# A change to a kernel

A Trainium2 kernel in raw Bass. Each change is traced through the code before it is run; then its result is given, and at the end why.

## The inputs

From the reference program:

~~~python
kernel_name = 'mk_gnn_ffn_d1_gnn_r32_30d5a1'
~~~

The reference program's inputs, by name, type and shape:

~~~text
x: float32 [3125, 256]
src: int32 [53125]
dst: int32 [53125]
edge_weight: float32 [53125]
L0_gnn_W1: float32 [256, 256]
L0_gnn_b1: float32 [256]
L0_gnn_W2: float32 [256, 256]
L0_gnn_b2: float32 [256]
L0_ffn_attention_mask: float32 [8, 1, 1, 128]
L0_ffn_wr: float32 [256, 1]
L0_ffn_br: float32 [1]
L0_ffn_w1: float32 [256, 1024]
L0_ffn_b1: float32 [1024]
L0_ffn_w2: float32 [1024, 256]
L0_ffn_b2: float32 [256]
~~~

## The kernel

This version passes the check below. Parts that the changes do not touch are left out, as marked.

~~~python
import concourse.bass as bass
from concourse import mybir
from contextlib import ExitStack
P = 128
N = 3125
D = 256
E = 53125
H = 1024
NB = -(-N // P)
NP = NB * P
KEEP = max(1, int(0.5 * N)) - 1
QT = -(-KEEP // P)
NCH = 5
TC = 84
assert NCH * TC * P >= E and TC % 12 == 0 and TC % 2 == 0
STEPS = TC + NB - 1
assert STEPS % 12 == 0 and STEPS <= P and TC < P
RING = TC // 2
U = 12
HG = U // 2
NS = 6
NG = TC // U
SG = STEPS // U
BG = 3
assert SG == 3 * BG and NG == 2 * BG + 1
EPS = 1e-5
BIG = 3.0e38
XP = 5
XB = NB // XP
def build(nc, x, src, dst, w_edge, W1, b1, W2, b2, wr, br, fw1, fb1, fw2, fb2, out):
# ... lines 31 to 33 left out
    ALU = mybir.AluOpType
    ACT = mybir.ActivationFunctionType
    AX = mybir.AxisListType
    DVE = [mybir.EngineType.DVE]
    PE = [mybir.EngineType.PE]
    ctx = ExitStack()
    with ctx:
        def sb(name, shape, dt=f32):
            return ctx.enter_context(nc.sbuf_tensor(name, shape, dt))
        def sem(name):
            return ctx.enter_context(nc.semaphore(name))
        ego_rows = nc.dram_tensor("ego_rows", [NP, D], f32, kind="Internal").ap()
        xn2_rows = nc.dram_tensor("xn2_rows", [NP, D], f32, kind="Internal").ap()
        base_rows = nc.dram_tensor("base_rows", [NP, D], f32, kind="Internal").ap()
        X = sb("X", [P, NB, D])
        EGO = sb("EGO", [P, NB, D])
        SIDE = sb("SIDE", [P, NB + 1, D])
        ROWS = sb("ROWS", [P, RING * D])
        EDGE_SRC = sb("EDGE_SRC", [P, NCH * TC], i32)
        EDGE_DST = sb("EDGE_DST", [P, NCH * TC], i32)
        EDGE_W = sb("EDGE_W", [P, NCH * TC])
        OH = sb("OH", [P, NB * TC], bf16)
        CNT = sb("CNT", [P, NB * TC])
        IOTA = sb("IOTA", [P, (NB + 1) * P])
        IDENT = sb("IDENT", [P, P])
        LOWER = sb("LOWER", [P, P])
        BELOW = sb("BELOW", [P, P])
        ONES = sb("ONES", [P, P])
        ONESB = sb("ONESB", [P, P], bf16)
        ZEROB = sb("ZEROB", [P, NB], bf16)
        PIDX = sb("PIDX", [P, 1])
        W1S = sb("W1S", [P, 2, D])
        W2S = sb("W2S", [P, 2, D])
        BROW = sb("BROW", [3, 3, D])
        BREST = sb("BREST", [3, 3, D])
        BHI = sb("BHI", [3, 3, D], bf16)
        BPART = sb("BPART", [3, 3, D], bf16)
        FW1 = sb("FW1", [P, 2, H])
        FB1 = sb("FB1", [P, H // P])
        WRB = sb("WRB", [P, D])
        BRB = sb("BRB", [P, 1])
        BLK = sb("BLK", [P, TC], i32)
        POSF = sb("POSF", [P, TC])
        POSI = sb("POSI", [P, TC], i32)
        QR = sb("QR", [P, 2, TC], i32)
        QRF = sb("QRF", [P, 2, TC])
        KEYF = sb("KEYF", [P, TC])
        CX = sb("CX", [P, NB + 1])
        NCNT = sb("NCNT", [P, NB])
        BASE = sb("BASE", [P, NB])
        SM_I = sb("SM_I", [P, 4, NB + 1], i32)
        SM_F = sb("SM_F", [P, 8, NB + 1])
        STEPV = sb("STEPV", [P, 8])
        TAB = sb("TAB", [1, 2, STEPS], i32)
        TABP = sb("TABP", [1, 2, STEPS], i32)
        OHQ = sb("OHQ", [P, 2, HG, TC], bf16)
        PSEL = sb("PSEL", [P, U, P])
        PVAL = sb("PVAL", [P, U, 2 * TC])
        SKEY = sb("SKEY", [P, TC], i32)
        SHI = sb("SHI", [P, TC], i32)
        SDST = sb("SDST", [P, 2, TC], i32)
        SSRC = sb("SSRC", [P, 2, TC])
        SW = sb("SW", [P, 2, TC])
        SEL = sb("SEL", [P, 4, P])
        STAT = sb("STAT", [P, NB, 6])
        MV = sb("MV", [P, NB, 2])
        RS = sb("RS", [P, 4, NB])
        WT = sb("WT", [P, NB])
        perm_ps = ctx.enter_context(nc.psum_tensor("perm_ps", [P, 512], f32))
        step_ps = [ctx.enter_context(nc.psum_tensor(f"step_ps{i}", [P, 512], f32)) for i in range(2)]
        small_ps = ctx.enter_context(nc.psum_tensor("small_ps", [P, 512], f32))
        wide_ps = [ctx.enter_context(nc.psum_tensor(f"wide_ps{i}", [P, 512], f32)) for i in range(4)]
        def step_out(k):
            return (*step_ps, *wide_ps[0:2])[k % 4][:, 0:D]
# ... lines 108 to 115 left out
        s_pe_seen = sem("s_pe_seen")
# ... lines 117 to 120 left out
        s_mixT_mm = sem("s_mixT_mm")
        s_mixT = sem("s_mixT")
        s_ego_dram = sem("s_ego_dram")
        s_dve = sem("s_dve")
# ... lines 125 to 139 left out
        s_added = sem("s_added")
        s_mixs = sem("s_mixs")
        s_mixp = sem("s_mixp")
        s_gnn = sem("s_gnn")
        s_relu = sem("s_relu")
        s_leak = sem("s_leak")
        s_x2 = sem("s_x2")
        s_var2 = sem("s_var2")
        s_std2 = sem("s_std2")
        s_xn2 = sem("s_xn2")
        s_sum2 = sem("s_sum2")
        s_tok_dram = sem("s_tok_dram")
        s_base_dram = sem("s_base_dram")
        s_wt = sem("s_wt")
        s_wrow_mm = sem("s_wrow_mm")
        s_wrow = sem("s_wrow")
        s_ties = sem("s_ties")
        s_beats = sem("s_beats")
# ... lines 158 to 172 left out
        XN2 = EGO
        BASE2 = SIDE[:, 0:NB, :]
        FW2 = CNT[:, 0:H // P * D].rearrange("p (k n) -> p k n", k=H // P)
        XFLAT = X[:, :, :].rearrange("p b d -> p (b d)")
        WROW = XFLAT[:, 0:NP]
        BEATS = ROWS[:, 0:NP].bitcast(bf16).rearrange("p (k n) -> p k n", k=2)
        KSEL = ROWS[:, NP:2 * NP].rearrange("p (b m) -> p b m", b=NB)
        KVAL = ROWS[:, 2 * NP:2 * NP + NB * 2 * QT].rearrange("p (b k q) -> p b k q", b=NB, k=2)
        KOH = ROWS[:, 2 * NP + NB * 2 * QT:2 * NP + NB * 3 * QT].rearrange("p (b q) -> p b q", b=NB)
        TOK = ROWS[:, 0:8 * D]
        TOKT = ROWS[:, 8 * D:16 * D]
        HT = ROWS[:, 16 * D:32 * D].rearrange("p (k n) -> p k n", k=H // P)
        TBASE = ROWS[:, 32 * D:40 * D]
        YOUT = XFLAT[:, 0:8 * D]
        MIX = ROWS[:, 0:8 * D].rearrange("p (k m d) -> p k m d", k=4, m=2)
        MIXT = ROWS[:, 8 * D:12 * D].rearrange("p (k a n) -> p k a n", k=2, a=4)
        RELU = ROWS[:, 12 * D:16 * D].rearrange("p (k d) -> p k d", k=2)
        SCR = ROWS[:, 16 * D:(16 + XB) * D]
        CMPT = sb("CMPT", [P, 2, P])
        NODE = sb("NODE", [P, NB])
        LATER = sb("LATER", [P, NB])
        BEATEN = sb("BEATEN", [P, NB])
        SLOT = sb("SLOT", [P, QT])
        KEPT = sb("KEPT", [P, QT], i32)
        KEPTO = sb("KEPTO", [P, QT], i32)
        KEPTW = sb("KEPTW", [P, QT])
        KF = sb("KF", [P, 3, NB])
        KI = sb("KI", [P, 3, NB], i32)
        KQR = sb("KQR", [P, 2, NB])
        GROUPS = [list(range(q, min(q + 4, QT))) for q in range(0, QT, 4)]
        block = ctx.enter_context(nc.Block())
        @block.sync
        def _(sp):
            xv = x.rearrange("(b p) d -> p b d", p=P)
            sp.dma_start(EDGE_SRC[:, :], src).then_inc(s_edges, 16)
            sp.dma_start(EDGE_DST[:, :], dst).then_inc(s_edges, 16)
            sp.dma_start(EDGE_W[:, :], w_edge).then_inc(s_edges, 16)
            for i in range(XP):
                sp.dma_start(X[:, i * XB:(i + 1) * XB, :], xv[:, i * XB:(i + 1) * XB, :]).then_inc(s_xin[i], 16)
            sp.dma_start(W1S[:, :, :], W1.rearrange("(k p) n -> p k n", p=P)).then_inc(s_wts, 16)
            sp.dma_start(W2S[:, :, :], W2.rearrange("(k p) n -> p k n", p=P)).then_inc(s_wts, 16)
            sp.dma_start(BROW[:, 0, :], bass.AP(tensor=b1.tensor, offset=0, ap=[[0, 3], [1, D]])).then_inc(s_wts, 16)
            sp.dma_start(BROW[:, 1, :], bass.AP(tensor=b2.tensor, offset=0, ap=[[0, 3], [1, D]])).then_inc(s_wts, 16)
            sp.dma_start(BROW[:, 2, :], bass.AP(tensor=fb2.tensor, offset=0, ap=[[0, 3], [1, D]])).then_inc(s_wts, 16)
            sp.dma_start(FW1[:, :, :], fw1.rearrange("(k p) n -> p k n", p=P)).then_inc(s_wts, 16)
            sp.dma_start(FB1[:, :], fb1).then_inc(s_wts, 16)
            sp.dma_start(WRB[:, :], bass.AP(tensor=wr.tensor, offset=0, ap=[[0, P], [1, D]])).then_inc(s_wts, 16)
            sp.dma_start(BRB[:, :], bass.AP(tensor=br.tensor, offset=0, ap=[[0, P], [1, 1]])).then_inc(s_wts, 16)
            ev = ego_rows.rearrange("(b p) d -> p b d", p=P)
            for i in range(XP):
                sp.wait_ge(s_ego, i + 1)
                sp.dma_start(ev[:, i * XB:(i + 1) * XB, :], EGO[:, i * XB:(i + 1) * XB, :]).then_inc(s_ego_dram, 16)
            sp.wait_ge(s_tab, NCH)
            sp.dma_start(FW2, fw2.rearrange("(k p) n -> p k n", p=P)).then_inc(s_fw2, 16)
            nv = xn2_rows.rearrange("(b p) d -> p b d", p=P)
            ov = out.rearrange("(b p) d -> p b d", p=P)
            bv = base_rows.rearrange("(b p) d -> p b d", p=P)
            for i in range(XP):
                part = slice(i * XB, (i + 1) * XB)
                sp.wait_ge(s_xn2, i + 1)
                sp.dma_start(nv[:, part, :], XN2[:, part, :]).then_inc(s_tok_dram, 16)
                sp.wait_ge(s_sum2, i + 1)
                sp.dma_start(bv[:, part, :], BASE2[:, part, :]).then_inc(s_tok_dram, 16)
                sp.dma_start(ov[:, part, :], BASE2[:, part, :]).then_inc(s_base_dram, 16)
            sp.wait_ge(s_ego_dram, 16 * XP)
            sp.wait_ge(s_tok_dram, 32 * XP)
            sp.wait_ge(s_base_dram, 16 * XP)
            sp.wait_ge(s_out, 16 * QT)
        def mix_sum(pool, b, k):
            pool.tensor_tensor(MIX[:, k, 0, :], EGO[:, bass.ds(b, 1), :].rearrange("p a d -> p (a d)"),
                               SIDE[:, bass.ds(b, 1), :].rearrange("p a d -> p (a d)"), ALU.add).then_inc(s_mixs, 1)
        @block.gpsimd
        def _(pool):
            pool.iota(IOTA[:, 0:P], pattern=[[1, P]], base=0, channel_multiplier=0,
                      allow_small_or_imprecise_dtypes=True).then_inc(s_const, 1)
            pool.iota(PIDX[:, :], pattern=[[0, 1]], base=0, channel_multiplier=1,
                      allow_small_or_imprecise_dtypes=True).then_inc(s_const, 1)
            pool.iota(NODE[:, :], pattern=[[P, NB]], base=0, channel_multiplier=1,
                      allow_small_or_imprecise_dtypes=True).then_inc(s_const, 1)
            pool.iota(LATER[:, :], pattern=[[-P, NB]], base=NP - P, channel_multiplier=0,
                      allow_small_or_imprecise_dtypes=True).then_inc(s_const, 1)
            pool.iota(SLOT[:, :], pattern=[[P, QT]], base=0, channel_multiplier=1,
                      allow_small_or_imprecise_dtypes=True).then_inc(s_const, 1)
            pool.memset(IDENT[:, :], 0.0).then_inc(s_pool, 1)
            pool.memset(ONES[:, :], 1.0).then_inc(s_pool, 1)
            pool.wait_ge(s_pool, 2)
            pool.affine_select(out=IDENT[:, :], in_=IDENT[:, :], compare_op=ALU.not_equal, fill=1.0,
                               base=0, pattern=[[-1, P]], channel_multiplier=1).then_inc(s_const, 1)
            pool.affine_select(out=LOWER[:, :], in_=ONES[:, :], compare_op=ALU.is_gt, fill=0.0,
                               base=0, pattern=[[1, P]], channel_multiplier=-1).then_inc(s_const, 1)
            pool.affine_select(out=BELOW[:, :], in_=ONES[:, :], compare_op=ALU.is_gt, fill=0.0,
                               base=0, pattern=[[-1, P]], channel_multiplier=1).then_inc(s_const, 1)
            pool.iota(IOTA[:, P:(NB + 1) * P], pattern=[[1, NB * P]], base=P, channel_multiplier=0,
                      allow_small_or_imprecise_dtypes=True).then_inc(s_late_const, 1)
            pool.memset(SIDE[:, :, :], 0.0).then_inc(s_late_const, 1)
            def gathers(c, par, first=False):
# ... lines 269 to 289 left out
            for k in range(2):
                pool.tensor_copy(BHI[:, :, :], rest[:, :, :]).then_inc(s_bias, 1)
                pool.wait_ge(s_bias, 3 * k + 1)
                pool.tensor_tensor(BHI[:, :, :], BHI[:, :, :], BELOW[0:3, k:k + 1].unsqueeze(2).to_broadcast([3, 3, D]),
                                   ALU.mult).then_inc(s_bias, 1)
                pool.wait_ge(s_bias, 3 * k + 2)
                pool.tensor_tensor(BREST[:, :, :], rest[:, :, :], BHI[:, :, :], ALU.subtract).then_inc(s_bias, 1)
                pool.wait_ge(s_bias, 3 * k + 3)
                rest = BREST
            pool.tensor_copy(BPART[:, :, :], BREST[:, :, :]).then_inc(s_bias, 1)
            pool.wait_ge(s_added, NCH * STEPS)
            for b in range(4):
                mix_sum(pool, b, b)
            with pool.Fori(1, NB // 4) as i:
                for k in range(4):
                    pool.wait_ge(s_mixT_mm, i * 4 + k - 3)
                    mix_sum(pool, i * 4 + k, k)
            pool.wait_ge(s_mixT_mm, NB - 4)
            mix_sum(pool, NB - 1, 0)
            with pool.Fori(0, XP) as i:
                pool.wait_ge(s_xn2, i + 1)
                pool.tensor_tensor(BASE2[:, bass.ds(i * XB, XB), :], X[:, bass.ds(i * XB, XB), :],
                                   XN2[:, bass.ds(i * XB, XB), :], ALU.add).then_inc(s_sum2, 1)
            def store_kept(q):
                pool.wait_ge(s_y, q + 1)
                pool.indirect_dma_start(
                    out=out, out_offset=bass.IndirectOffsetOnAxis(ap=KEPTO[:, q:q + 1], axis=0),
                    in_=YOUT[:, (q % 8) * D:(q % 8 + 1) * D], in_offset=None,
                    bounds_check=NP - 1, oob_is_err=False).then_inc(s_out, 16)
            pool.wait_ge(s_kept, 1)
            pool.wait_ge(s_tok_dram, 32 * XP)
            pool.wait_ge(s_base_dram, 16 * XP)
# ... lines 322 to 344 left out
        def _(act):
# ... lines 346 to 376 left out
            def copy_mix(b, k, first=False):
                act.wait_ge(s_mixT_mm, b + 1)
                if not first:
                    act.wait_ge(s_gnn, b - 1)
                act.activation(MIXT[:, k % 2, :, :].rearrange("p a n -> p (a n)"), step_ps[k % 2][:, :],
                               ACT.Copy).then_inc(s_mixT, 1)
            def relus(b, k, first=False):
                act.wait_ge(s_gnn, b + 1)
                if not first:
                    act.wait_ge(s_x2, b - 1)
                act.activation(RELU[:, k % 2, :], wide_ps[k % 2][:, :], ACT.Copy, scale=0.01).then_inc(s_relu, 1)
            copy_mix(0, 0, True)
            for b in range(4):
                copy_mix(b + 1, b + 1, b < 1)
                relus(b, b, b < 2)
# ... lines 392 to 395 left out
            relus(NB - 1, 0)
            act.wait_ge(s_var2, 1)
            act.activation(RS[:, 1, :], RS[:, 0, :], ACT.Sqrt).then_inc(s_std2, 1)
            act.wait_ge(s_sum2, XP)
            for i in range(-(-NB // 4)):
                n = min(4, NB - 4 * i)
                act.wait_ge(s_wrow_mm, i + 1)
                act.activation(WROW[:, i * 512:i * 512 + n * P], wide_ps[i % 4][:, 0:n * P], ACT.Copy).then_inc(s_wrow, 1)
            pair = 0
            for g, tiles in enumerate(GROUPS):
# ... lines 406 to 423 left out
        def _(dve):
            chain = {"base": 0, "n": 0}
            def link(ins):
                chain["n"] += 1
                ins.then_inc(s_dve, 1)
                dve.wait_ge(s_dve, chain["base"] + chain["n"])
            def rsqrt_newton(v, s, y, t):
                link(nc.vector.reciprocal(y, s))
                link(nc.vector.tensor_tensor(t, y, y, ALU.mult))
                link(nc.vector.tensor_tensor(t, t, v, ALU.mult))
                link(nc.vector.tensor_scalar(t, t, -0.5, 1.5, ALU.mult, ALU.add))
                link(nc.vector.tensor_tensor(y, y, t, ALU.mult))
# ... lines 436 to 486 left out
            def destination_tiles(c, g, h):
                dve.wait_ge(s_perm, (c * NG + g) * 2 + h - 1)
                if h:
                    dve.wait_ge(s_pval, (c + 1) * NG + g)
                nc.vector.tensor_tensor(OHQ[:, h, :, :], IOTA[:, 0:TC].unsqueeze(1).to_broadcast([P, HG, TC]),
                                        QRF[:, 0, bass.ds(g * U + h * HG, HG)].unsqueeze(2).to_broadcast([P, HG, TC]),
                                        ALU.is_equal).then_inc(s_ohq, 1)
            def key_values(c, g):
                n = (c * NG + g) * 2 + 1
                dve.wait_ge(s_ohq, n + 1)
                dve.wait_ge(s_perm_used, (n - 1) * HG + 1)
                nc.vector.tensor_tensor(PVAL[:, HG:U, 0:TC], OHQ[:, 1, :, :],
                                        KEYF[:, bass.ds(g * U + HG, HG)].unsqueeze(2).to_broadcast([P, HG, TC]),
                                        ALU.mult).then_inc(s_pval, 1)
            def wrap_up(c, par):
                start = chain["n"]
                dve.wait_ge(s_perm_used, (c + 1) * TC + 1)
                nc.vector.tensor_copy(SW[:, par, :], perm_ps[:, TC:2 * TC])
                link(nc.vector.tensor_copy(SKEY[:, :], perm_ps[:, 0:TC]))
                nc.vector.tensor_scalar(SDST[:, par, :], SKEY[:, :], 4095, None, ALU.bitwise_and)
                link(nc.vector.tensor_scalar(SHI[:, :], SKEY[:, :], 12, None, ALU.logical_shift_right))
                nc.vector.tensor_copy(SSRC[:, par, :], SHI[:, :]).then_inc(s_sorted, 1)
                return chain["n"] - start
# ... lines 510 to 515 left out
            def statistics(i):
                part = slice(i * XB, (i + 1) * XB)
                dve.wait_ge(s_xin[i], 16)
                for b in range(i * XB, (i + 1) * XB):
                    last = nc.vector.bn_stats(STAT[:, b, :], X[:, b, :])
                link(last)
                for b in range(i * XB, (i + 1) * XB):
                    last = nc.vector.bn_aggr(MV[:, b, :], STAT[:, b, :])
                link(last)
                nc.vector.tensor_scalar(RS[:, 0, part], MV[:, part, 1], EPS, None, ALU.add).then_inc(s_var, 1)
            def normalise(i):
                part = slice(i * XB, (i + 1) * XB)
                dve.wait_ge(s_std, i + 1)
                rsqrt_newton(RS[:, 0, part], RS[:, 1, part], RS[:, 2, part], RS[:, 3, part])
                for b in range(i * XB, (i + 1) * XB):
                    last = nc.vector.tensor_scalar(EGO[:, b, :], X[:, b, :], MV[:, b, 0:1], RS[:, 2, b:b + 1],
                                                   ALU.subtract, ALU.mult)
                last.then_inc(s_ego, 1)
            def first_tiles(h):
                if h >= 2:
                    dve.wait_ge(s_pval, h - 1)
                nc.vector.tensor_tensor(OHQ[:, h % 2, :, :], IOTA[:, 0:TC].unsqueeze(1).to_broadcast([P, HG, TC]),
                                        QRF[:, 0, h * HG:(h + 1) * HG].unsqueeze(2).to_broadcast([P, HG, TC]),
                                        ALU.is_equal).then_inc(s_ohq, 1)
            def first_values(h):
                dve.wait_ge(s_ohq, h + 1)
                if h >= 2:
                    dve.wait_ge(s_perm_used, (h - 1) * HG + 1)
                slots = slice(h % 2 * HG, (h % 2 + 1) * HG)
                nc.vector.tensor_tensor(PVAL[:, slots, 0:TC], OHQ[:, h % 2, :, :],
                                        KEYF[:, h * HG:(h + 1) * HG].unsqueeze(2).to_broadcast([P, HG, TC]), ALU.mult)
                nc.vector.tensor_tensor(PVAL[:, slots, TC:2 * TC], OHQ[:, h % 2, :, :],
                                        EDGE_W[:, h * HG:(h + 1) * HG].unsqueeze(2).to_broadcast([P, HG, TC]),
                                        ALU.mult).then_inc(s_pval, 1)
# ... lines 550 to 564 left out
            def load_steps(par, m):
                v = nc.values_load_multi_w_load_instructions(
                    TAB[0:1, par, bass.ds(m, 4)], engines=DVE, min_val=0, max_val=NB * P + P - 1,
                    skip_runtime_bounds_check_because="from the step table")[1]
                return [((x & (P - 1)).with_bounds(min_val=0, max_val=TC - 1), (x >> 7).with_bounds(min_val=0, max_val=NB)) for x in v]
            def step_sel(m, s, tile, blk, par):
                if s >= 4:
                    dve.wait_ge(s_step, m + s - 3)
                nc.vector.tensor_scalar(SEL[:, s % 4, :], IOTA[:, bass.ds(blk * P, P)],
                                        SSRC[:, par, bass.ds(tile, 1)], SW[:, par, bass.ds(tile, 1)],
                                        ALU.is_equal, ALU.mult).then_inc(s_sel, 1)
            def step_add(m, s, blk):
                dve.wait_ge(s_step, m + s + 1)
                if s:
                    dve.wait_ge(s_added, m + s)
                part = SIDE[:, bass.ds(blk, 1), :].rearrange("p a d -> p (a d)")
                nc.vector.tensor_tensor(part, part, step_out(s), ALU.add).then_inc(s_added, 1)
# ... lines 582 to 601 left out
            def chunk(c, par, more):
                dve.wait_ge(s_tab, c + 1)
                dve.wait_ge(s_sorted, c + 1)
                if more:
                    chain["base"], chain["n"] = before + c * per_chunk, 0
                    sort(c + 1, 1 - par)
                    destination_tiles(c + 1, 0, 0)
                    destination_tiles(c + 1, 0, 1)
                    with dve.Fori(0, 2) as i:
                        body(c, par, i * BG, tiles_of=c + 1, permuted=BG)
                    body(c, par, 2 * BG, tiles_of=c + 1, permuted=1, ends=True, wrap=(c + 1, 1 - par))
                else:
                    with dve.Fori(0, 3) as i:
                        body(c, par, i * BG)
# ... lines 616 to 620 left out
            def mix_prod(b, k):
                nc.vector.tensor_tensor(MIX[:, k, 1, :], EGO[:, bass.ds(b, 1), :].rearrange("p a d -> p (a d)"),
                                        SIDE[:, bass.ds(b, 1), :].rearrange("p a d -> p (a d)"), ALU.mult).then_inc(s_mixp, 1)
            def residual(b, kr, n0):
                xb = X[:, bass.ds(b, 1), :].rearrange("p a d -> p (a d)")
                dve.wait_ge(s_relu, b + 1)
                nc.vector.tensor_tensor(RELU[:, kr, :], RELU[:, kr, :], wide_ps[kr][:, :], ALU.max).then_inc(s_leak, 1)
                dve.wait_ge(s_leak, b + 1)
                link(nc.vector.tensor_tensor(xb, xb, RELU[:, kr, 0:D], ALU.add))
                ins = nc.vector.tensor_tensor(xb, xb, RELU[:, kr, D:2 * D], ALU.add)
                ins.then_inc(s_x2, 1)
                dve.wait_ge(s_x2, b + 1)
                nc.vector.bn_stats(STAT[:, bass.ds(b, 1), :].rearrange("p a s -> p (a s)"), xb)
            dve.wait_ge(s_added, NCH * STEPS)
            for b in range(4):
                mix_prod(b, b)
            gbase = chain["base"]
            with dve.Fori(1, NB // 4) as i:
                for k in range(4):
                    dve.wait_ge(s_mixT_mm, i * 4 + k - 3)
                    mix_prod(i * 4 + k, k)
                    chain["base"], chain["n"] = gbase + (i - 1) * 4 + k, 0
                    residual((i - 1) * 4 + k, k % 2, None)
            done = NB - 1 - 4
            chain["base"], chain["n"] = gbase + done, 0
            dve.wait_ge(s_mixT_mm, NB - 4)
            mix_prod(NB - 1, 0)
            for b in range(done, NB):
                residual(b, b % 2, None)
            link(nc.vector.memset(CMPT[:, 0, 0:1], 0.0))
            for b in range(NB):
                last = nc.vector.bn_aggr(MV[:, b, :], STAT[:, b, :])
            link(last)
            nc.vector.tensor_scalar(RS[:, 0, :], MV[:, :, 1], EPS, None, ALU.add).then_inc(s_var2, 1)
            dve.wait_ge(s_std2, 1)
            rsqrt_newton(RS[:, 0, :], RS[:, 1, :], RS[:, 2, :], RS[:, 3, :])
            with dve.Fori(0, XP) as i:
                for k in range(XB):
                    b = i * XB + k
                    last = nc.vector.tensor_scalar(XN2[:, bass.ds(b, 1), :], X[:, bass.ds(b, 1), :],
                                                   MV[:, bass.ds(b, 1), 0:1], RS[:, 2, bass.ds(b, 1)],
                                                   ALU.subtract, ALU.mult)
                last.then_inc(s_xn2, 1)
                dve.wait_ge(s_xn2, i + 1)
                for k in range(XB):
                    b = i * XB + k
                    last = nc.vector.scalar_tensor_tensor(SCR[:, k * D:(k + 1) * D], XN2[:, bass.ds(b, 1), :].rearrange("p a d -> p (a d)"),
                                                          1.0, WRB[:, :], ALU.mult, ALU.mult,
                                                          accum_out=WT[:, bass.ds(b, 1)])
                last.then_inc(s_wt, 1)
                dve.wait_ge(s_wt, i + 1)
            link(nc.vector.tensor_scalar(WT[:, :], WT[:, :], BRB[:, 0:1], None, ALU.add))
            link(nc.vector.tensor_scalar(KF[:, 0, :], NODE[:, :], float(N), None, ALU.is_lt))
            link(nc.vector.tensor_scalar(KF[:, 1, :], KF[:, 0, :], 1.0, BIG, ALU.subtract, ALU.mult))
            link(nc.vector.tensor_tensor(WT[:, :], WT[:, :], KF[:, 0, :], ALU.mult))
            nc.vector.tensor_tensor(WT[:, :], WT[:, :], KF[:, 1, :], ALU.add).then_inc(s_wt, 1)
            dve.wait_ge(s_wt, XP + 1)
            dve.wait_ge(s_wrow, -(-NB // 4))
            link(nc.vector.memset(BEATEN[:, NB - 1:NB], 0.0))
            for b in range(NB):
# ... lines 681 to 685 left out
                nc.vector.scalar_tensor_tensor(CMPT[:, b % 2, :], WROW[:, own], w, LOWER[:, :],
                                               ALU.is_equal, ALU.mult).then_inc(s_ties, 1)
                if b < NB - 1:
                    nc.vector.tensor_scalar(cmp[:, (b + 1) * P:NP], WROW[:, (b + 1) * P:NP], w, 0.0, ALU.is_le,
                                            ALU.add, accum_out=BEATEN[:, b:b + 1])
                dve.wait_ge(s_ties, b + 1)
                nc.vector.scalar_tensor_tensor(cmp[:, own], WROW[:, own], w, CMPT[:, b % 2, :],
                                               ALU.is_lt, ALU.add).then_inc(s_beats, 1)
            dve.wait_ge(s_beats, NB)
            link(nc.vector.tensor_tensor(LATER[:, :], LATER[:, :], BEATEN[:, :], ALU.subtract))
            dve.wait_ge(s_beats_used, NB)
            link(nc.vector.tensor_tensor(KF[:, 0, :], LATER[:, :], small_ps[:, 0:NB], ALU.add))
            link(nc.vector.tensor_scalar(KF[:, 1, :], KF[:, 0, :], float(KEEP), None, ALU.is_lt))
            link(nc.vector.tensor_tensor_scan(KF[:, 2, :], KF[:, 1, :], KF[:, 1, :], 0.0, ALU.add, ALU.max))
            nc.vector.tensor_scalar(KF[:, 1, :], KF[:, 1, :], -4096.0, 4095.0, ALU.mult, ALU.add).then_inc(s_rank, 1)
            dve.wait_ge(s_rank_mm, 1)
            dve.wait_ge(s_rank, 1)
# ... lines 703 to 732 left out
        def _(pe):
            pe.wait_ge(s_const, 8)
            def sort(c):
                pe.wait_ge(s_hist, c + 1)
                nc.tensor.matmul(small_ps[:, 0:NB], LOWER[:, :], NCNT[:, :], start=True, stop=False)
                nc.tensor.matmul(small_ps[:, 0:NB], ONES[:, :], CX[:, 0:NB], start=False, stop=True)
                nc.tensor.matmul(small_ps[:, 32:32 + NB + 1], ONES[:, :], CX[:, :], start=True, stop=True).then_inc(s_base, 1)
                pe.wait_ge(s_stepv, c + 1)
                for k in range(2):
                    last = nc.tensor.matmul(small_ps[0:1, 64 + k * STEPS:64 + (k + 1) * STEPS], STEPV[:, k + 1:k + 2],
                                            IDENT[:, 0:STEPS], start=True, stop=True)
                last.then_inc(s_tabmm, 1)
            def permute_tile(c, g, k, start, stop, first_chunk=False):
                if k % HG == 0:
                    pe.wait_ge(s_perm, (c * NG + g) * 2 + k // HG + 1)
                    if first_chunk:
                        pe.wait_ge(s_pval, g * 2 + k // HG + 1)
                    elif k // HG == 1:
                        pe.wait_ge(s_pval, (c + 1) * NG + g + 1)
                nc.tensor.matmul(perm_ps[:, 0:2 * TC], PSEL[:, k, :], PVAL[:, k, :],
                                 start=start, stop=stop).then_inc(s_perm_used, 1)
            def load_tiles(par, g):
                return nc.values_load_multi_w_load_instructions(
                    TABP[0:1, par, bass.ds(g * U, U)], engines=PE, min_val=0, max_val=(RING - 1) * D,
                    skip_runtime_bounds_check_because="from the step table")[1]
# ... lines 758 to 775 left out
            def permutes(c, g, start, stop):
                for k in range(U):
                    permute_tile(c, g, k, start and k == 0, stop and k == U - 1, first_chunk=True)
# ... lines 779 to 784 left out
            def chunk(c, par, more):
                pe.wait_ge(s_tab, c + 1)
                if more:
                    sort(c + 1)
                    pe.wait_ge(s_sorted, c + 1)
                    body(c, par, 0, permuted=BG, cn=c + 1, start=True)
                    body(c, par, BG, permuted=BG, cn=c + 1)
                    body(c, par, 2 * BG, gathered=1, permuted=1, cn=c + 1, stop=True)
                else:
                    with pe.Fori(0, 2) as i:
                        body(c, par, i * BG)
                    body(c, par, 2 * BG, gathered=1)
# ... lines 797 to 802 left out
            def transposes(b, k, first=False):
                pe.wait_ge(s_mixs, b + 1)
                pe.wait_ge(s_mixp, b + 1)
                if not first:
                    pe.wait_ge(s_mixT, b - 1)
                for m in range(2):
                    for h in range(2):
                        last = nc.tensor.transpose(step_ps[k % 2][:, (2 * m + h) * P:(2 * m + h + 1) * P],
                                                   MIX[:, k % 4, m, h * P:(h + 1) * P], IDENT[:, :])
                last.then_inc(s_mixT_mm, 1)
            def layers(b, k, first=False):
                pe.wait_ge(s_mixT, b + 1)
                if not first:
                    pe.wait_ge(s_leak, b - 1)
                for m, wm in enumerate((W1S, W2S)):
                    o = wide_ps[k % 2][:, m * D:(m + 1) * D]
                    for h in range(2):
                        nc.tensor.matmul(o, MIXT[:, k % 2, 2 * m + h, :], wm[:, h, :], start=(h == 0), stop=False)
                    last = nc.tensor.matmul(o, ONESB[0:3, :], BPART[0:3, m, :], start=False, stop=True)
                last.then_inc(s_gnn, 1)
            pe.wait_ge(s_added, NCH * STEPS)
            transposes(0, 0, True)
            for b in range(4):
                transposes(b + 1, b + 1, b < 1)
                layers(b, b, b < 2)
# ... lines 828 to 832 left out
            pe.wait_ge(s_wt, XP + 1)
            pe.wait_ge(s_leak, NB)
            for i in range(-(-NB // 4)):
                if i >= 4:
                    pe.wait_ge(s_wrow, i - 3)
                for n in range(min(4, NB - 4 * i)):
                    b = 4 * i + n
                    last = nc.tensor.transpose(wide_ps[i % 4][:, n * P:(n + 1) * P],
                                               WT[:, b:b + 1].to_broadcast([P, P]), IDENT[:, :])
                last.then_inc(s_wrow_mm, 1)
            pe.wait_ge(s_wrow, -(-NB // 4))
            nc.tensor.matmul(small_ps[:, 0:NB], ONESB[:, :], ZEROB[:, :], start=True, stop=False)
            for b in range(NB):
                pe.wait_ge(s_beats, b + 1)
                for i in range(b, NB):
                    last = nc.tensor.matmul(small_ps[:, i:i + 1], BEATS[:, b % 2, i * P:(i + 1) * P], ONESB[:, 0:1],
# ... lines 849 to 859 left out
            def token_transposes(g):
                for pair, (gg, j) in enumerate(pairs):
                    if gg != g:
                        continue
                    if pair >= 2:
                        pe.wait_ge(s_tokT, pair - 1)
                    for n, q in enumerate(GROUPS[g][j:j + 2]):
                        pe.wait_ge(s_tokens[q % 4], 16 * (q // 4 + 1))
                        for h in range(2):
                            last = nc.tensor.transpose(step_ps[pair % 2][:, h * 256 + n * P:h * 256 + (n + 1) * P],
                                                       TOK[:, (q % 8) * D + h * P:(q % 8) * D + (h + 1) * P], IDENT[:, :])
                    last.then_inc(s_tokT_mm, 1)
# ... lines 872 to 895 left out
_INS = ["x", "src", "dst", "edge_weight", "L0_gnn_W1", "L0_gnn_b1", "L0_gnn_W2", "L0_gnn_b2",
        "L0_ffn_wr", "L0_ffn_br", "L0_ffn_w1", "L0_ffn_b1", "L0_ffn_w2", "L0_ffn_b2"]
def kernel(**inputs):
# ... lines 899 to 905 left out
    def edges(v, fill):
        w = np.full((NCH * TC * P,), fill, v.dtype)
        w[:E] = v
        return w.reshape(P, NCH * TC)
# ... lines 910 to 920 left out
    ap = {k: nc.dram_tensor(f"in_{k}", v.shape, _mybir.dt.from_np(v.dtype), kind="ExternalInput").ap()
          for k, v in arrays.items()}
    out = nc.dram_tensor("out_rows", (NP, D), _mybir.dt.float32, kind="ExternalOutput").ap()
# ... lines 924 to 929 left out
~~~

## The check

Each version is built for the chip and then run in the instruction-level simulator with its race detector on. The run must end, and the outputs must be finite and agree with the reference within bounds. A version can fail by a data race, a semaphore race, a deadlock, NaN or inf, wrong values, a read of memory that it has not written, or a refusal by the build. The simulator fills memory that was never written with NaN and refuses most reads of bytes that still belong to an earlier tile. The race detector takes semaphore waits and drains, with what follows from them, as order. Queue order serves between TensorE's matmuls and transposes, except in the row-tile case below; on another engine it does not order a compute instruction's write after an earlier compute instruction's read, whatever the distance. It also counts as data races, when nothing orders them, two engines on one PSUM bank and 32-partition quadrant, reads included; two matmuls from different row tiles of one tiling mode into one bank and quadrant; and two Pool instructions in which different Q7 cores both read or both write the same 16 partitions, the cores being counted from each operand's start partition. A wait on an engine's compute instruction covers its earlier compute instructions. Most reads of SBUF or PSUM bytes last written under another tensor's name are refused, padding included.

## Change 1, to the kernel above

~~~diff
--- before.py
+++ after.py
@@ -27,6 +27,7 @@
 BIG = 3.0e38
 XP = 5
 XB = NB // XP
+LG = -(-NB // 4)
 def build(nc, x, src, dst, w_edge, W1, b1, W2, b2, wr, br, fw1, fb1, fw2, fb2, out):
     f32 = mybir.dt.float32
     i32 = mybir.dt.int32
@@ -113,6 +114,7 @@
         s_const = sem("s_const")
         s_late_const = sem("s_late_const")
         s_pool_seen = sem("s_pool_seen")
+        s_dve_seen = sem("s_dve_seen")
         s_pe_seen = sem("s_pe_seen")
         s_pool = sem("s_pool")
         s_var = sem("s_var")
@@ -138,8 +140,7 @@
         s_sel = sem("s_sel")
         s_step = sem("s_step")
         s_added = sem("s_added")
-        s_mixs = sem("s_mixs")
-        s_mixp = sem("s_mixp")
+        s_mix = sem("s_mix")
         s_gnn = sem("s_gnn")
         s_relu = sem("s_relu")
         s_leak = sem("s_leak")
@@ -153,7 +154,6 @@
         s_wt = sem("s_wt")
         s_wrow_mm = sem("s_wrow_mm")
         s_wrow = sem("s_wrow")
-        s_ties = sem("s_ties")
         s_beats = sem("s_beats")
         s_beats_used = sem("s_beats_used")
         s_rank = sem("s_rank")
@@ -186,12 +186,11 @@
         YOUT = XFLAT[:, 0:8 * D]
         MIX = ROWS[:, 0:8 * D].rearrange("p (k m d) -> p k m d", k=4, m=2)
         MIXT = ROWS[:, 8 * D:12 * D].rearrange("p (k a n) -> p k a n", k=2, a=4)
-        RELU = ROWS[:, 12 * D:16 * D].rearrange("p (k d) -> p k d", k=2)
+        RELU = ROWS[:, 24 * D:32 * D].rearrange("p (k d) -> p k d", k=4)
         SCR = ROWS[:, 16 * D:(16 + XB) * D]
-        CMPT = sb("CMPT", [P, 2, P])
         NODE = sb("NODE", [P, NB])
         LATER = sb("LATER", [P, NB])
-        BEATEN = sb("BEATEN", [P, NB])
+        BEATEN = sb("BEATEN", [P, 2, NB])
         SLOT = sb("SLOT", [P, QT])
         KEPT = sb("KEPT", [P, QT], i32)
         KEPTO = sb("KEPTO", [P, QT], i32)
@@ -227,20 +226,26 @@
             nv = xn2_rows.rearrange("(b p) d -> p b d", p=P)
             ov = out.rearrange("(b p) d -> p b d", p=P)
             bv = base_rows.rearrange("(b p) d -> p b d", p=P)
-            for i in range(XP):
-                part = slice(i * XB, (i + 1) * XB)
+            for i in range(LG):
+                part = slice(4 * i, min(4 * i + 4, NB))
                 sp.wait_ge(s_xn2, i + 1)
                 sp.dma_start(nv[:, part, :], XN2[:, part, :]).then_inc(s_tok_dram, 16)
                 sp.wait_ge(s_sum2, i + 1)
                 sp.dma_start(bv[:, part, :], BASE2[:, part, :]).then_inc(s_tok_dram, 16)
                 sp.dma_start(ov[:, part, :], BASE2[:, part, :]).then_inc(s_base_dram, 16)
             sp.wait_ge(s_ego_dram, 16 * XP)
-            sp.wait_ge(s_tok_dram, 32 * XP)
-            sp.wait_ge(s_base_dram, 16 * XP)
+            sp.wait_ge(s_tok_dram, 32 * LG)
+            sp.wait_ge(s_base_dram, 16 * LG)
             sp.wait_ge(s_out, 16 * QT)
-        def mix_sum(pool, b, k):
-            pool.tensor_tensor(MIX[:, k, 0, :], EGO[:, bass.ds(b, 1), :].rearrange("p a d -> p (a d)"),
-                               SIDE[:, bass.ds(b, 1), :].rearrange("p a d -> p (a d)"), ALU.add).then_inc(s_mixs, 1)
+        def mix(pool, b, k):
+            ego = EGO[:, bass.ds(b, 1), :].rearrange("p a d -> p (a d)")
+            side = SIDE[:, bass.ds(b, 1), :].rearrange("p a d -> p (a d)")
+            pool.tensor_tensor(MIX[:, k, 0, :], ego, side, ALU.add)
+            pool.tensor_tensor(MIX[:, k, 1, :], ego, side, ALU.mult).then_inc(s_mix, 1)
+        def base_sum(pool, at, n, i):
+            pool.wait_ge(s_xn2, i + 1)
+            pool.tensor_tensor(BASE2[:, bass.ds(at, n), :], X[:, bass.ds(at, n), :],
+                               XN2[:, bass.ds(at, n), :], ALU.add).then_inc(s_sum2, 1)
         @block.gpsimd
         def _(pool):
             pool.iota(IOTA[:, 0:P], pattern=[[1, P]], base=0, channel_multiplier=0,
@@ -249,7 +254,7 @@
                       allow_small_or_imprecise_dtypes=True).then_inc(s_const, 1)
             pool.iota(NODE[:, :], pattern=[[P, NB]], base=0, channel_multiplier=1,
                       allow_small_or_imprecise_dtypes=True).then_inc(s_const, 1)
-            pool.iota(LATER[:, :], pattern=[[-P, NB]], base=NP - P, channel_multiplier=0,
+            pool.iota(LATER[:, :], pattern=[[-P, NB]], base=NP - 1, channel_multiplier=-1,
                       allow_small_or_imprecise_dtypes=True).then_inc(s_const, 1)
             pool.iota(SLOT[:, :], pattern=[[P, QT]], base=0, channel_multiplier=1,
                       allow_small_or_imprecise_dtypes=True).then_inc(s_const, 1)
@@ -299,17 +304,20 @@
             pool.tensor_copy(BPART[:, :, :], BREST[:, :, :]).then_inc(s_bias, 1)
             pool.wait_ge(s_added, NCH * STEPS)
             for b in range(4):
-                mix_sum(pool, b, b)
-            with pool.Fori(1, NB // 4) as i:
+                mix(pool, b, b)
+            def mix_group(i):
                 for k in range(4):
                     pool.wait_ge(s_mixT_mm, i * 4 + k - 3)
-                    mix_sum(pool, i * 4 + k, k)
+                    mix(pool, i * 4 + k, k)
+            mix_group(1)
+            with pool.Fori(2, NB // 4) as i:
+                mix_group(i)
+                base_sum(pool, (i - 2) * 4, 4, i - 2)
             pool.wait_ge(s_mixT_mm, NB - 4)
-            mix_sum(pool, NB - 1, 0)
-            with pool.Fori(0, XP) as i:
-                pool.wait_ge(s_xn2, i + 1)
-                pool.tensor_tensor(BASE2[:, bass.ds(i * XB, XB), :], X[:, bass.ds(i * XB, XB), :],
-                                   XN2[:, bass.ds(i * XB, XB), :], ALU.add).then_inc(s_sum2, 1)
+            mix(pool, NB - 1, 0)
+            base_sum(pool, NB - 9, 4, LG - 3)
+            base_sum(pool, NB - 5, 4, LG - 2)
+            base_sum(pool, NB - 1, 1, LG - 1)
             def store_kept(q):
                 pool.wait_ge(s_y, q + 1)
                 pool.indirect_dma_start(
@@ -317,8 +325,8 @@
                     in_=YOUT[:, (q % 8) * D:(q % 8 + 1) * D], in_offset=None,
                     bounds_check=NP - 1, oob_is_err=False).then_inc(s_out, 16)
             pool.wait_ge(s_kept, 1)
-            pool.wait_ge(s_tok_dram, 32 * XP)
-            pool.wait_ge(s_base_dram, 16 * XP)
+            pool.wait_ge(s_tok_dram, 32 * LG)
+            pool.wait_ge(s_base_dram, 16 * LG)
             for g, tiles in enumerate(GROUPS):
                 for q in tiles:
                     s = q % 8
@@ -383,20 +391,25 @@
             def relus(b, k, first=False):
                 act.wait_ge(s_gnn, b + 1)
                 if not first:
-                    act.wait_ge(s_x2, b - 1)
-                act.activation(RELU[:, k % 2, :], wide_ps[k % 2][:, :], ACT.Copy, scale=0.01).then_inc(s_relu, 1)
+                    act.wait_ge(s_x2, b - 3)
+                act.activation(RELU[:, k % 4, :], wide_ps[k % 4][:, :], ACT.Copy, scale=0.01).then_inc(s_relu, 1)
+            def root(n, i):
+                act.wait_ge(s_var2, i + 1)
+                act.activation(RS[:, 1, 0:n], RS[:, 0, 0:n], ACT.Sqrt).then_inc(s_std2, 1)
             copy_mix(0, 0, True)
             for b in range(4):
                 copy_mix(b + 1, b + 1, b < 1)
-                relus(b, b, b < 2)
+                relus(b, b, True)
             with act.Fori(1, NB // 4) as i:
                 for k in range(4):
                     copy_mix(i * 4 + k + 1, k + 1)
                     relus(i * 4 + k, k)
+                    if k == 0:
+                        root(4, i - 1)
             relus(NB - 1, 0)
-            act.wait_ge(s_var2, 1)
-            act.activation(RS[:, 1, :], RS[:, 0, :], ACT.Sqrt).then_inc(s_std2, 1)
-            act.wait_ge(s_sum2, XP)
+            root(4, LG - 2)
+            root(1, LG - 1)
+            act.wait_ge(s_sum2, LG)
             for i in range(-(-NB // 4)):
                 n = min(4, NB - 4 * i)
                 act.wait_ge(s_wrow_mm, i + 1)
@@ -618,10 +631,7 @@
                 chunk(i * 2 + 1, 1, True)
             chunk(NCH - 1, 0, False)
             chain["base"], chain["n"] = before + (NCH - 1) * per_chunk, 0
-            def mix_prod(b, k):
-                nc.vector.tensor_tensor(MIX[:, k, 1, :], EGO[:, bass.ds(b, 1), :].rearrange("p a d -> p (a d)"),
-                                        SIDE[:, bass.ds(b, 1), :].rearrange("p a d -> p (a d)"), ALU.mult).then_inc(s_mixp, 1)
-            def residual(b, kr, n0):
+            def residual(b, kr):
                 xb = X[:, bass.ds(b, 1), :].rearrange("p a d -> p (a d)")
                 dve.wait_ge(s_relu, b + 1)
                 nc.vector.tensor_tensor(RELU[:, kr, :], RELU[:, kr, :], wide_ps[kr][:, :], ALU.max).then_inc(s_leak, 1)
@@ -630,69 +640,77 @@
                 ins = nc.vector.tensor_tensor(xb, xb, RELU[:, kr, D:2 * D], ALU.add)
                 ins.then_inc(s_x2, 1)
                 dve.wait_ge(s_x2, b + 1)
-                nc.vector.bn_stats(STAT[:, bass.ds(b, 1), :].rearrange("p a s -> p (a s)"), xb)
-            dve.wait_ge(s_added, NCH * STEPS)
-            for b in range(4):
-                mix_prod(b, b)
-            gbase = chain["base"]
-            with dve.Fori(1, NB // 4) as i:
-                for k in range(4):
-                    dve.wait_ge(s_mixT_mm, i * 4 + k - 3)
-                    mix_prod(i * 4 + k, k)
-                    chain["base"], chain["n"] = gbase + (i - 1) * 4 + k, 0
-                    residual((i - 1) * 4 + k, k % 2, None)
-            done = NB - 1 - 4
-            chain["base"], chain["n"] = gbase + done, 0
-            dve.wait_ge(s_mixT_mm, NB - 4)
-            mix_prod(NB - 1, 0)
-            for b in range(done, NB):
-                residual(b, b % 2, None)
-            link(nc.vector.memset(CMPT[:, 0, 0:1], 0.0))
-            for b in range(NB):
-                last = nc.vector.bn_aggr(MV[:, b, :], STAT[:, b, :])
-            link(last)
-            nc.vector.tensor_scalar(RS[:, 0, :], MV[:, :, 1], EPS, None, ALU.add).then_inc(s_var2, 1)
-            dve.wait_ge(s_std2, 1)
-            rsqrt_newton(RS[:, 0, :], RS[:, 1, :], RS[:, 2, :], RS[:, 3, :])
-            with dve.Fori(0, XP) as i:
-                for k in range(XB):
-                    b = i * XB + k
-                    last = nc.vector.tensor_scalar(XN2[:, bass.ds(b, 1), :], X[:, bass.ds(b, 1), :],
-                                                   MV[:, bass.ds(b, 1), 0:1], RS[:, 2, bass.ds(b, 1)],
+                dve.sem_inc(s_dve_seen, 1)
+                return nc.vector.bn_stats(STAT[:, kr, :], xb)
+            def variances(at, n, i):
+                for k in range(n):
+                    last = nc.vector.bn_aggr(MV[:, k, :], STAT[:, k, :])
+                link(last)
+                nc.vector.tensor_scalar(RS[:, 0, 0:n], MV[:, 0:n, 1], EPS, None, ALU.add).then_inc(s_var2, 1)
+            def inverse_deviations(at, n, i):
+                dve.wait_ge(s_std2, i + 1)
+                rsqrt_newton(RS[:, 0, 0:n], RS[:, 1, 0:n], RS[:, 2, 0:n], RS[:, 3, 0:n])
+            def normalise2(at, n, i):
+                for k in range(n):
+                    b = bass.ds(at + k, 1)
+                    last = nc.vector.tensor_scalar(XN2[:, b, :], X[:, b, :], MV[:, k, 0:1], RS[:, 2, k:k + 1],
                                                    ALU.subtract, ALU.mult)
                 last.then_inc(s_xn2, 1)
+            def weights(at, n, i):
                 dve.wait_ge(s_xn2, i + 1)
-                for k in range(XB):
-                    b = i * XB + k
-                    last = nc.vector.scalar_tensor_tensor(SCR[:, k * D:(k + 1) * D], XN2[:, bass.ds(b, 1), :].rearrange("p a d -> p (a d)"),
-                                                          1.0, WRB[:, :], ALU.mult, ALU.mult,
-                                                          accum_out=WT[:, bass.ds(b, 1)])
+                if n == 4:
+                    for k in range(n):
+                        b = bass.ds(at + k, 1)
+                        last = nc.vector.scalar_tensor_tensor(SCR[:, k * D:(k + 1) * D],
+                                                              XN2[:, b, :].rearrange("p a d -> p (a d)"),
+                                                              1.0, WRB[:, :], ALU.mult, ALU.mult, accum_out=WT[:, b])
+                else:
+                    last = nc.vector.scalar_tensor_tensor(SCR[:, 0:D], XN2[:, at, :], 1.0, WRB[:, :],
+                                                          ALU.mult, ALU.mult, accum_out=WT[:, at:at + 1])
                 last.then_inc(s_wt, 1)
                 dve.wait_ge(s_wt, i + 1)
+            parts = (variances, inverse_deviations, normalise2, weights)
+            gbase = chain["base"]
+            for k in range(4):
+                last = residual(k, k)
+            link(last)
+            before_loop, per_group = chain["n"], 4 + 1 + 1 + 5
+            with dve.Fori(1, NB // 4) as i:
+                chain["base"], chain["n"] = gbase + before_loop + (i - 1) * per_group, 0
+                for k in range(4):
+                    parts[k]((i - 1) * 4, 4, i - 1)
+                    last = residual(i * 4 + k, k)
+                link(last)
+                assert chain["n"] == per_group
+            chain["base"], chain["n"] = gbase + before_loop + (NB // 4 - 1) * per_group, 0
+            for k in range(4):
+                parts[k](NB - 5, 4, LG - 2)
+                if k == 0:
+                    link(residual(NB - 1, 0))
+            for part in parts:
+                part(NB - 1, 1, LG - 1)
             link(nc.vector.tensor_scalar(WT[:, :], WT[:, :], BRB[:, 0:1], None, ALU.add))
             link(nc.vector.tensor_scalar(KF[:, 0, :], NODE[:, :], float(N), None, ALU.is_lt))
             link(nc.vector.tensor_scalar(KF[:, 1, :], KF[:, 0, :], 1.0, BIG, ALU.subtract, ALU.mult))
             link(nc.vector.tensor_tensor(WT[:, :], WT[:, :], KF[:, 0, :], ALU.mult))
             nc.vector.tensor_tensor(WT[:, :], WT[:, :], KF[:, 1, :], ALU.add).then_inc(s_wt, 1)
-            dve.wait_ge(s_wt, XP + 1)
+            dve.wait_ge(s_wt, LG + 1)
             dve.wait_ge(s_wrow, -(-NB // 4))
-            link(nc.vector.memset(BEATEN[:, NB - 1:NB], 0.0))
+            link(nc.vector.memset(BEATEN[:, 1, NB - 1:NB], 0.0))
             for b in range(NB):
                 w = WT[:, b:b + 1]
                 if b >= 2:
                     dve.wait_ge(s_beats_used, b - 1)
                 cmp = BEATS[:, b % 2, :]
                 own = slice(b * P, (b + 1) * P)
-                nc.vector.scalar_tensor_tensor(CMPT[:, b % 2, :], WROW[:, own], w, LOWER[:, :],
-                                               ALU.is_equal, ALU.mult).then_inc(s_ties, 1)
                 if b < NB - 1:
                     nc.vector.tensor_scalar(cmp[:, (b + 1) * P:NP], WROW[:, (b + 1) * P:NP], w, 0.0, ALU.is_le,
-                                            ALU.add, accum_out=BEATEN[:, b:b + 1])
-                dve.wait_ge(s_ties, b + 1)
-                nc.vector.scalar_tensor_tensor(cmp[:, own], WROW[:, own], w, CMPT[:, b % 2, :],
-                                               ALU.is_lt, ALU.add).then_inc(s_beats, 1)
+                                            ALU.add, accum_out=BEATEN[:, 1, b:b + 1])
+                nc.vector.scalar_tensor_tensor(cmp[:, own], WROW[:, own], w, LOWER[:, :], ALU.is_le, ALU.mult,
+                                               accum_out=BEATEN[:, 0, b:b + 1]).then_inc(s_beats, 1)
             dve.wait_ge(s_beats, NB)
-            link(nc.vector.tensor_tensor(LATER[:, :], LATER[:, :], BEATEN[:, :], ALU.subtract))
+            link(nc.vector.tensor_tensor(LATER[:, :], LATER[:, :], BEATEN[:, 0, :], ALU.subtract))
+            link(nc.vector.tensor_tensor(LATER[:, :], LATER[:, :], BEATEN[:, 1, :], ALU.subtract))
             dve.wait_ge(s_beats_used, NB)
             link(nc.vector.tensor_tensor(KF[:, 0, :], LATER[:, :], small_ps[:, 0:NB], ALU.add))
             link(nc.vector.tensor_scalar(KF[:, 1, :], KF[:, 0, :], float(KEEP), None, ALU.is_lt))
@@ -801,8 +819,7 @@
             pe.wait_ge(s_wts, 144)
             pe.wait_ge(s_bias, 7)
             def transposes(b, k, first=False):
-                pe.wait_ge(s_mixs, b + 1)
-                pe.wait_ge(s_mixp, b + 1)
+                pe.wait_ge(s_mix, b + 1)
                 if not first:
                     pe.wait_ge(s_mixT, b - 1)
                 for m in range(2):
@@ -813,9 +830,9 @@
             def layers(b, k, first=False):
                 pe.wait_ge(s_mixT, b + 1)
                 if not first:
-                    pe.wait_ge(s_leak, b - 1)
+                    pe.wait_ge(s_leak, b - 3)
                 for m, wm in enumerate((W1S, W2S)):
-                    o = wide_ps[k % 2][:, m * D:(m + 1) * D]
+                    o = wide_ps[k % 4][:, m * D:(m + 1) * D]
                     for h in range(2):
                         nc.tensor.matmul(o, MIXT[:, k % 2, 2 * m + h, :], wm[:, h, :], start=(h == 0), stop=False)
                     last = nc.tensor.matmul(o, ONESB[0:3, :], BPART[0:3, m, :], start=False, stop=True)
@@ -824,13 +841,13 @@
             transposes(0, 0, True)
             for b in range(4):
                 transposes(b + 1, b + 1, b < 1)
-                layers(b, b, b < 2)
+                layers(b, b, True)
             with pe.Fori(1, NB // 4) as i:
                 for k in range(4):
                     transposes(i * 4 + k + 1, k + 1)
                     layers(i * 4 + k, k)
             layers(NB - 1, 0)
-            pe.wait_ge(s_wt, XP + 1)
+            pe.wait_ge(s_wt, LG + 1)
             pe.wait_ge(s_leak, NB)
             for i in range(-(-NB // 4)):
                 if i >= 4:
~~~

### Trace

**Step 1. Hunks in order.**
- Constant LG = 7 (NB = 25, NB//4 = 6).
- Semaphores: s_dve_seen and s_mix added; s_mixs, s_mixp and s_ties removed.
- RELU moves to ROWS 24D:32D with 4 slots; CMPT is removed; BEATEN becomes [P, 2, NB].
- SP stores go by groups of 4 tiles. Pool `mix` does sum and product; `base_sum` is added.
- LATER iota has base NP-1 and multiplier -1.
- Pool: mix_group and base_sum are interleaved; DRAM waits use LG.
- ACT: relus use 4 slots; `root` runs per group.
- DVE: products removed; group statistics, normalise and weights are interleaved; the comparison is rewritten.
- PE: one s_mix wait; wide_ps[k % 4]; s_leak wait is b - 3; s_wt wait is LG + 1.

**Step 2. Mix on Pool.** Mixes run b = 0..3, 4..7 by mix_group(1), 8..23 by i = 2..5, then 24: s_mix ends at 25. PE's last `transposes` is b = 24 and waits for 25. The increment sits on the product, and a wait on it covers the sum before it. Slot reuse: mix(8, 0) waits s_mixT_mm >= 5, which is the transposes of tile 4; mix(24, 0) waits for 21, tile 20. Both Pool instructions start at partition 0, so each Q7 core keeps its own partitions. fp32 add and mult touch SBUF only.

**Step 3. Does DVE miss the removed `wait_ge(s_added, NCH * STEPS)`?** Its first `residual` waits s_relu >= 1. ACT raises that after s_gnn, which PE raises after its own s_added and s_mix waits. The old step reads and adds are therefore ordered before X, RELU and wide_ps are used.

**Step 4. PSUM banks.** layers(b) for b < 4 uses four separate banks, after s_added. layers(4) waits s_leak >= 1, so DVE has read bank 0, and its s_relu wait put ACT's read earlier. layers(21) waits for 18, tile 17, same bank 1. layers(24) waits for 21, tile 20. ACT and DVE take turns on a bank through s_relu. step_ps keeps its s_mixT wait. No bank conflict follows.

**Step 5. RELU slots.** The four slots of 2D fill 6144..8191, inside 42D = 10752. relus(4) waits s_x2 >= 1; relus(24) waits for 21. Tile b-4's second add is complete each time. SCR uses 4096..5119, MIX 0..2047 and MIXT 2048..3071, all disjoint from RELU. KSEL, KVAL and KOH overlap it later, after ranking; their writers are left out, but DVE has passed the last s_x2 wait long before ranking. BEATS covers 0..3199 and is written after s_wrow, which follows PE's last MIX and MIXT reads.

**Step 6. The s_dve chain.** The first four residuals link once each, then `link(last)` gives 5 = before_loop. One trip has four residual links, one in variances, five in rsqrt_newton and one final: 11. per_group = 4 + 1 + 1 + 5 = 11. Trip i = 1 starts at gbase + 5, i = 3 at gbase + 27, i = 5 at gbase + 49, and the tail at gbase + 60 = 5 + 5*11. Every threshold equals the count of earlier increments plus one. s_dve_seen is only incremented, with no printed wait on it.

**Step 7. Reused statistics.** Can residual(4i, 0) overwrite STAT[0] while bn_aggr reads it? `link(last)` in variances closes that before the residual starts. STAT[0..3] are ready through the previous trip's `link(last)`. MV is next written after `wait_ge(s_xn2, i + 1)` in weights, so normalise2 has finished reading MV and RS[:, 2]. RS[:, 0] is next written after the Newton links; ACT's read of it precedes s_std2. ACT's write of RS[:, 1] waits s_var2, which DVE raises after the old reciprocal link. In the tail, residual(24, 0) writes STAT[0] after the group-5 link and is itself linked.

**Step 8. Counts of groups.** DVE loop groups are 0..4, the tail does 5 and 6: s_var2, s_std2 and s_xn2 end at 7. ACT roots are 0..4, 5 and 6. Pool sums are 0..3 in the loop at tiles 0, 4, 8, 12, then 16, 20 and 24. SP uses slices 0:4 up to 24:25, so s_tok_dram ends at 224 = 32*7 and s_base_dram at 112. s_wt is 7, then 8 after the mask; PE waits for 8.

**Step 9. Can the interleaving lock up?** Pool at i = 2 has issued mixes through 11 and waits s_xn2 >= 1. DVE reaches that in trip 1 at k = 2, after residual(5), which needs ACT through copy_mix(6) and relus(5). Those mixes exist. ACT's root(0) follows relus(4) and waits for variances(0), which DVE runs before residual(4). At i = 5 Pool waits for group 3, needing residual(17) while mixes through 23 exist. The sum of group 4 needs residual(21), with all 25 mixes done. In the tail ACT does relus(24) before root(5), and DVE needs them in that order. No cycle.

**Step 10. EGO and SIDE overwritten early.** normalise2 writes EGO tiles of group i-1 after DVE waited s_relu for all of them; that chain reaches back through s_mix to Pool's reads. base_sum overwrites SIDE tiles that Pool itself read, and Pool order alone would not do. Its `pool.wait_ge(s_xn2, i + 1)` carries the chain Pool mix, PE, ACT, DVE, Pool, so the reads are complete. X in those tiles is final by then; DVE is writing other tiles. WROW overwrites X only after `act.wait_ge(s_sum2, LG)`.

**Step 11. Ranking.** LOWER is 1 for column > partition. Node i = 128b + p now counts later nodes with w_j <= w_i: in its own block through BEATEN[:, 0], in later blocks through BEATEN[:, 1]. LATER = 3199 - 128b - p is exactly the number of later nodes, 3199 for the first and 0 for the last. LATER minus both counts is the later nodes that beat i; the PE column sums add earlier nodes that win or tie. This equals the old rank, ties to the lower index included. The counts are exact in fp32. A mult with accum_out sums, as the WT dot product already relies on. The bf16 mask holds 0 or 1.

**Step 12. Does dropping s_ties expose a read?** CMPT is gone, so nothing printed consumes an intermediate. s_beats on the last DVE instruction covers the tensor_scalar before it. BEATEN[:, 1, 24] comes from the linked memset. The two LATER subtractions are separated by a link. BEATS reuse keeps s_beats_used >= b - 1.

**Step 13. Operands and left-out lines.** WRB arrives before use through PE's s_wts wait, then s_gnn and s_relu. SBUF shrinks: CMPT gives back 1024 bytes against 100 for BEATEN. The bodies of gathers, sort and body are left out in part, and the verdict does not rest on them.

**Step 14. Forecast.** No fault follows from the printed lines. The riskiest new access is base_sum's write into SIDE beside Pool's own earlier mix reads, closed by `pool.wait_ge(s_xn2, i + 1)`. The remaining doubt is the builder's acceptance of the bf16 output with accum_out in scalar_tensor_tensor. The version is expected to pass.

Verdict before the run: it passes the check (chance of passing: 84 in 100).

### Result

The version passed the check.

## Why change 1 passed

A near version failed with a data race:

~~~text
RaceCondition: Single-core race (core 0)
READ(RS) without proper synchronization with prior op WRITE(RS) which is DVE instruction #1715, but this READ is only synchronized with DVE instructions through #1714.
Prior Instruction I-10013 : DVE Reciprocal wait:S[s_std2]>=6 out=[dt.float32@RS_set+50:[[100, 128], [1, 4]]] in=[dt.float32@RS_set+25:[[100, 128], [1, 4]]]  update:S[s_dve]++1
Current Instruction I-10015 : DVE TensorTensor wait:S[s_dve]>=224 out=[dt.float32@RS_set+75:[[100, 128], [1, 4]]] in=[dt.float32@RS_set+50:[[100, 128], [1, 4]], dt.float32@RS_set+50:[[100, 128], [1, 4]]] op=AluOpType.mult  update:S[s_dve]++1
~~~

From that version to this one:

~~~diff
--- before.py
+++ after.py
@@ -687,6 +687,5 @@
                 parts[k](NB - 5, 4, LG - 2)
                 if k == 0:
-                    last = residual(NB - 1, 0)
-            link(last)
+                    link(residual(NB - 1, 0))
             for part in parts:
                 part(NB - 1, 1, LG - 1)
~~~

The easy place to break is the DVE tail, where `link(residual(NB - 1, 0))` stands between `variances` and the Newton chain. `link` adds an `s_dve` increment to the instruction handed to it and counts it at the moment of the call. The threshold that follows is sound when all counted increments come from instructions up to that one, and no later-counted increment sits earlier in the queue.

Take B as the base of the tail. Here variances gives B+1, the residual's inner link B+2, its `bn_stats` B+3, and the reciprocal B+4. The next multiply therefore waits for the reciprocal itself.

In the near version `last = residual(NB - 1, 0)` stayed unlinked until `link(last)` after the parts loop. That call still put the increment on the early `bn_stats`, while the count gave the reciprocal B+3. The `bn_stats` increment brings the semaphore to B+3 before the reciprocal finishes. The message shows this pair: the reciprocal waiting `s_std2>=6` (group 5) is #1715, and the multiply with `S[s_dve]>=224` is covered through #1714.

The counting rule comes from the code, the race from the message. The Vector engine page also says the DRAIN does not make a same-engine read-after-write safe. In the main loop `link(last)` follows the last `residual` directly, so position and count agree.

On a chip. No chip run of this version is shown, and a pass in the simulator leaves that open.

The trace in hindsight. The forecast was right. Step 6 fixed the bases (5, 11 per group, tail at gbase + 60), and step 7 named the deciding line: `residual(24, 0)` "is itself linked". Neither step spelled out that the position of that link matters; the tail's own counts were not written one by one. The bases recount as 5 + 11·(i − 1), the groups as 7, and `s_tok_dram` as 32·7 = 224. Step 5 left the writers of KSEL, KVAL and KOH open because they are not printed, and step 13 set aside the left-out bodies. The pass settles, for the builder and simulator, the doubt in step 14 about a bf16 output together with `accum_out`.

To carry over. Where a helper attaches an increment to an instruction but counts it at call time, check in every reordered or interleaved tail that the helper is called before any later counted instruction is issued, and write out position against threshold.
